# A change to a kernel

A Trainium2 kernel in raw Bass. Each change is traced through the code before it is run; then its result is given, and at the end why.

## The inputs

The reference program's inputs, by name, type and shape:

~~~text
L0_attn_x: float32 [8, 512, 256]
L0_attn_ln_w: float32 [256]
L0_attn_ln_b: float32 [256]
L0_attn_Wq: float32 [256, 256]
L0_attn_Wk: float32 [256, 256]
L0_attn_Wv: float32 [256, 512]
L0_attn_Wg: float32 [256, 512]
L0_attn_g_norm_w: float32 [128]
L0_attn_Wo: float32 [512, 256]
L0_ffn_wqkv: float32 [2, 256, 1536]
L0_ffn_q_scale: float32 [2, 64]
L0_ffn_k_scale: float32 [2, 64]
L0_ffn_wo: float32 [2, 512, 256]
L0_ffn_ln_g: float32 [2, 256]
L0_ffn_ln_b: float32 [2, 256]
L0_ffn_w1: float32 [2, 256, 1364]
L0_ffn_b1: float32 [2, 1364]
L0_ffn_w2: float32 [2, 682, 256]
L0_ffn_b2: float32 [2, 256]
L1_attn_W_DQ: float32 [256, 64]
L1_attn_W_UQ: float32 [64, 256]
L1_attn_W_QR: float32 [64, 128]
L1_attn_W_DKV: float32 [256, 64]
L1_attn_W_UK: float32 [64, 256]
L1_attn_W_UV: float32 [64, 256]
L1_attn_W_KR: float32 [256, 8]
L1_attn_W_O: float32 [256, 256]
L1_ffn_gate_w: float32 [256, 8]
L1_ffn_w1: float32 [8, 256, 1024]
L1_ffn_w2: float32 [8, 1024, 256]
~~~

## The kernel

This version passes the check below. Parts that the changes do not touch are left out, as marked.

~~~python
import concourse.bass as bass
from concourse import mybir
from contextlib import ExitStack
import numpy as np
F32 = mybir.dt.float32
BF16 = mybir.dt.bfloat16
I32 = mybir.dt.int32
ALU = mybir.AluOpType
ACT = mybir.ActivationFunctionType
AX = mybir.AxisListType
P = 128
B, T, D = 8, 512, 256
NT = T // P
DC = D // P
# ... lines 15 to 17 left out
DEPTH, HEADS, DH, WINDOW = 2, 8, 64, 128
INNER = HEADS * DH
HID = 682
HCH = 120
NHC = 6
HSZ = [min(HCH, HID - HCH * c) for c in range(NHC)]
# ... lines 24 to 26 left out
SQ24 = float(np.sqrt(np.float32(LDH + LDR)))
E, F = 8, 1024
# ... lines 29 to 37 stand in the diff
        for t in range(NT):
            j += ([("xT", t + 1)] if t + 1 < NT else []) + [("v", t)]
# ... lines 40 to 91 left out
    at, cols, firsts, before = 0, [], [], []
# ... lines 93 to 102 left out
def build(nc, I, O):
    x_d = I["x"].rearrange("b (t p) c -> b p t c", p=P)
    out_d = O.rearrange("b (t p) c -> (b t) p c", p=P)
    scratch = lambda n, s, dt=F32: nc.dram_tensor(n, s, dt, kind="Internal").ap()
    S = {
        "cur": scratch("cur_s", [B, P, NT, D]),
# ... lines 109 to 124 stand in the diff
    colsA, beforeA = ring(act_jobs(l))
    colsD, beforeD = ring(dve_jobs(l))
    ctx = ExitStack()
    with ctx:
        def sb(name, shape, dt=F32):
            return ctx.enter_context(nc.sbuf_tensor(f"L{l}_{name}", shape, dt))
        def sem(name):
            return ctx.enter_context(nc.semaphore(f"L{l}_{name}"))
# ... lines 133 to 142 left out
        for n, shape in (second if l else first) + both + layer:
# ... lines 144 to 146 left out
        St = sb("St", [P, NT, 2, DH])
        ident = sb("ident", [P, P])
        identb = sb("identb", [P, P], BF16)
        tri = sb("tri", [P, P])
# ... lines 151 to 157 stand in the diff
        z = sb("z", [P, NT, D])
        zT = sb("zT", [P, DC, T])
# ... lines 160 to 168 left out
        at = [0]
# ... lines 170 to 192 left out
        hT = qkT.rearrange("p c n -> p (c n)")[:, 0:NHC * T].rearrange("p (c n) -> p c n", c=NHC)
        gl = v_tm.rearrange("p t n -> p (t n)")[:, 0:2 * T].rearrange("p (b n) -> p b n", b=2)
        at[0] = 0
# ... lines 196 to 205 left out
        at[0] = behind
        aT = view(LG * T).rearrange("p (g n) -> p g n", g=LG)
        if l:
            Vaug = sb("Vaug", [P, NT, LH, 32])
            iota8 = sb("iota8", [P, NT, E])
# ... lines 211 to 217 stand in the diff
            rows_i = sb("rows_i", [P, 2 * NT], I32)
            zero_in = sem("zero_in")
        attn = z
        attnT = zT
        s2 = s_tm
# ... lines 223 to 239 left out
        def bsem(name):
            s = sem(name)
            per_batch.append(s)
            return s
        x_in = bsem("x_in")
# ... lines 245 to 249 left out
        v_step = bsem("v_step")
# ... lines 251 to 262 left out
        stores = bsem("stores")
        arrive = bsem("arrive")
        p_const = sem("p_const")
        go = {e: sem("go_" + e) for e in ("pe", "act", "dve", "pool")}
        if l == 0:
            var_first = sem("var_first")
            rstd_first = sem("rstd_first")
# ... lines 270 to 274 left out
        else:
# ... lines 276 to 278 left out
            kpad = bsem("kpad")
            lexp = bsem("lexp")
# ... lines 281 to 287 stand in the diff
        @block.sync
        def _(sp):
            for n in names:
                sp.dma_start(W[n][:], source[n]).then_inc(loaded, 16)
            if l:
                sp.dma_start(cin[:], S["cur"][0]).then_inc(loaded, 16)
            else:
                sp.dma_start(x_tm[:], x_d[0]).then_inc(loaded, 16)
            for n in others:
                sp.dma_start(W[n][:], source[n]).then_inc(loaded_rest, 16)
# ... lines 298 to 303 stand in the diff
                    sp.dma_start(s_tm[:], S["s"][b]).then_inc(x_in, 16)
                else:
                    sp.wait_ge(norm, NT)
                    sp.dma_start(x_tm[:], x_d[following]).then_inc(next_in, 16)
                for t in range(NT):
                    sp.wait_ge(outD, DJ["wo", t] + 1)
                    sp.dma_start(hB[1:P, t, :], cur[0:P - 1, t, P:D]).then_inc(shifted[t], 16)
                    if t == 0:
                        sp.dma_start(hB[0:1, 0, :], I["zrow"]).then_inc(shifted[t], 16)
                    else:
                        sp.dma_start(hB[0:1, t, :], cur[P - 1:P, t - 1, P:D]).then_inc(shifted[t], 16)
                if l == 0:
                    sp.wait_ge(outD, DJ["w2", NT - 1] + 1)
                    sp.dma_start(S["cur"][b], cur[:]).then_inc(stores, 16)
                    sp.wait_ge(outD, DJ["rout", NT - 1] + 1)
                    sp.dma_start(S["s"][b], s_tm[:]).then_inc(stores, 16)
                    sp.wait_ge(stores, 32)
                else:
# ... lines 322 to 332 stand in the diff
                sp.wait_ge(arrive, 4)
                for s in per_batch:
                    sp.sem_clear(s)
                for g in go.values():
                    sp.sem_inc(g, 1)
            with sp.Fori(0, B - 1) as b:
                batch(b, b + 1)
            batch(B - 1, B - 1)
            if l:
                sp.dma_start(S["count"], counts[:, 0, :]).then_inc(zero_in, 16)
# ... lines 343 to 349 stand in the diff
            def slotA(name):
                k = AJ[name]
                assert k == na[0], (name, k, na[0])
# ... lines 353 to 406 left out
                def values(g):
                    pe.wait_ge(masked, 4 * g + 4)
                    pe.wait_ge(outA, AJ["lv", NT - 1] + 1)
                    ps = slotA(("av", g))
                    for kt, off in enumerate(KEYS):
                        for i in range(4):
                            last = nc.tensor.matmul(ps[32 * i:32 * i + 32, kt * P:T], Vaug[:, kt, 4 * g + i, :],
                                                    Pl[:, g % 2, i, off:off + T - kt * P], start=(kt == 0), stop=(kt == NT - 1))
                    last.then_inc(mmA, 1)
# ... lines 416 to 584 left out
                    project(ps[:, 0:D], lambda c: hT[0:rows[c], c, tile_cols(t)], lambda c: W["w2"][0:rows[c], c, :], NHC).then_inc(mmD, 1)
# ... lines 586 to 613 left out
            def latent_attention():
                for t in range(NT):
                    act.wait_ge(outD, DJ["w2", t] + 1)
                    nc.scalar.activation(z[:, t, :], cur[:, t, :], ACT.Silu).then_inc(fin_silu, 1)
                for t in range(NT):
                    by_channel(("x1T", t), t)
                for t in range(NT):
                    ps = take(("lv", t))
                    nc.scalar.copy(Vaug[:, t, :, 0:LDH], ps[:, 0:D].rearrange("p (h d) -> p h d", h=LH)).then_inc(outA, 1)
                def av(g):
                    ps = take(("av", g))
                    nc.scalar.copy(aT[:, g, :], ps[:, 0:T]).then_inc(outA, 1)
                def pad_keys(g, i):
                    r = slice(32 * i, 32 * i + 32)
                    nc.scalar.copy(Kpad[r, g % 2, i, :], KT[r, g, :]).then_inc(kpad, 1)
                act.wait_ge(outD, DJ["kc", 0] + 1)
                for i in range(4):
                    pad_keys(0, i)
                act.wait_ge(outD, DJ["rt",] + 1)
                nc.scalar.activation(rt[:, 1], rt[:, 0], ACT.Exp).then_inc(a_step, 1)
                for g in range(LG):
                    for i in range(4):
                        act.wait_ge(outD, DJ["sc", 4 * g + i] + 1)
                        ph = Pl[:, g % 2, i, :]
                        nc.scalar.activation(ph, ph, ACT.Exp, scale=1.0 / SQ24).then_inc(lexp, 1)
                        if g < LG - 1:
                            pad_keys(g + 1, i)
                    if g > 0:
                        av(g - 1)
                av(LG - 1)
                for t in range(NT):
                    ps = take(("attnT", t))
                    nc.scalar.copy(attnT[:, :, t * P:(t + 1) * P], ps[:, 0:D].rearrange("p (c n) -> p c n", c=DC)).then_inc(outA, 1)
# ... lines 647 to 722 left out
        def _(pool):
            n = [0]
            def step(ins):
                n[0] += 1
                ins.then_inc(p_const, 1)
                pool.wait_ge(p_const, n[0])
            step(nc.gpsimd.memset(ident[:], 0.0))
            step(nc.gpsimd.affine_select(out=ident[:], in_=ident[:], compare_op=ALU.not_equal, fill=1.0, base=0,
                                         pattern=[[-1, P]], channel_multiplier=1))
            step(nc.gpsimd.tensor_copy(identb[:], ident[:]))
            step(nc.gpsimd.memset(tri[:], 1.0))
            step(nc.gpsimd.affine_select(out=tri[:], in_=tri[:], compare_op=ALU.is_ge, fill=0.0, base=0,
                                         pattern=[[1, P]], channel_multiplier=-1))
            step(nc.gpsimd.memset(maskw[:], 0.0))
            step(nc.gpsimd.affine_select(out=maskw[:, 0, :], in_=maskw[:, 0, :], compare_op=ALU.is_ge, fill=-1e30, base=0,
                                         pattern=[[1, P]], channel_multiplier=-1))
            step(nc.gpsimd.affine_select(out=maskw[:, 1, :], in_=maskw[:, 1, :], compare_op=ALU.is_ge, fill=-1e30, base=0,
                                         pattern=[[-1, P]], channel_multiplier=1))
            step(nc.gpsimd.memset(half[:], -0.5))
            if l:
                for e in range(E):
                    step(nc.gpsimd.memset(iota8[:, :, e:e + 1], float(E - e)))
                    step(nc.gpsimd.memset(region[:, :, e:e + 1], float(e * REG)))
# ... lines 746 to 751 stand in the diff
                step(nc.gpsimd.memset(Vaug[:], 0.0))
# ... lines 753 to 762 left out
            with pool.Fori(0, B) as b:
# ... lines 764 to 779 left out
                if l:
                    norm_scale(0)
                    norm_scale(1)
                    for g in range(LG):
                        pool.wait_ge(outD, DJ["lq", g] + 1)
                        nc.gpsimd.tensor_tensor(QT[:, g, :], rm1[:, g % 2, :], rm2[:, g % 2, :], ALU.add).then_inc(lq_rdy, 1)
                    for h in range(LH):
                        pool.wait_ge(lexp, h + 1)
                        ph = Pl[:, (h // 4) % 2, h % 4, :]
                        nc.gpsimd.tensor_tensor(ph[:, 0:P], ph[:, 0:P], tri[:], ALU.mult)
                        nc.gpsimd.tensor_tensor(ph[:, 512:640], ph[:, 512:640], tri[:], ALU.mult)
                        pair = ph[:, 896:1152].rearrange("p (a n) -> p a n", a=2)
                        nc.gpsimd.tensor_tensor(pair, pair, tri[:].unsqueeze(1).broadcast_to((P, 2, P)), ALU.mult).then_inc(masked, 1)
# ... lines 793 to 803 stand in the diff
                pool.wait_ge(go["pool"], 1)
                pool.sem_clear(go["pool"])
        @block.vector
        def _(dve):
# ... lines 808 to 814 left out
            def step(ins):
                ns[0] += 1
                ins.then_inc(v_step, 1)
                dve.wait_ge(v_step, ns[0])
# ... lines 819 to 860 left out
            def router_ranks():
                ps = take(("rank",))
                rank = ps[:, 0:NT * E].rearrange("p (t e) -> p t e", t=NT)
                total = ps[:, NT * E:2 * NT * E].rearrange("p (t e) -> p t e", t=NT)
                for t in range(NT):
                    step(nc.vector.tensor_tensor(counts[:, t + 1], total[:, t], counts[:, t], ALU.add))
                nc.vector.tensor_tensor(rt[:, 1], rank, counts[:, 0:NT], ALU.add).then_inc(outD, 1)
                dve.wait_ge(outD, DJ["rank",] + 1)
            def router_rows():
                step(nc.vector.tensor_tensor(rt[:, 2], rt[:, 1], region[:], ALU.add))
                for k in range(TOPK):
# ... lines 872 to 877 stand in the diff
                if t == 0:
                    dve.wait_ge(x_in, 32)
                dve.wait_ge(fin_silu, t + 1)
                step(nc.vector.tensor_tensor(z[:, t, :], z[:, t, :], s_tm[:, t, :], ALU.mult))
                nc.vector.tensor_tensor(x_tm[:, t, :], x_tm[:, t, :], z[:, t, :], ALU.add).then_inc(x1_rdy, 1)
                dve.wait_ge(x1_rdy, t + 1)
                ln_stats(t, [x_tm[:, t, :]])
            def latent_attention():
                gated_sum(NT - 1)
                ln_variances()
                dve.wait_ge(rstd, 2)
                for t in range(NT):
                    ln_apply(t, [x_tm[:, t, :]], xn)
# ... lines 891 to 894 left out
                nc.vector.tensor_tensor(rm2[:, 0, :], ps[:, T:2 * T], W["lsin"][:], ALU.mult).then_inc(outD, 1)
# ... lines 896 to 898 left out
                for g in range(LG):
                    ps = take(("kc", g))
                    nc.vector.tensor_tensor(KT[:, g, :], ps[:, 0:T], KrT, ALU.add).then_inc(outD, 1)
# ... lines 902 to 907 left out
                for h in range(LH):
# ... lines 909 to 913 left out
                    ph = Pl[:, g % 2]
# ... lines 915 to 917 left out
                    nc.vector.tensor_scalar(ph[:, i, 512:1024], ps, 80.0, -80.0, ALU.min, ALU.max).then_inc(outD, 1)
                    ps = take(("sc", h))
                    nc.vector.tensor_scalar(ph[:, i, 1024:1280], ps[:, 0:256], 80.0, -80.0, ALU.min, ALU.max).then_inc(outD, 1)
# ... lines 921 to 929 left out
                        router_rows()
# ... lines 931 to 936 stand in the diff
                    nc.vector.tensor_copy(s2[:, t, :], ps[:, 0:D]).then_inc(outD, 1)
            def by_token(g):
                ps = take(("aTM", g))
                pv = ps.rearrange("p (t h d) -> p t h d", t=NT, h=4)
                rg = rd[:, :, 4 * g:4 * g + 4]
                step(nc.vector.reciprocal(rg, pv[:, :, :, LDH]))
                nc.vector.tensor_tensor(attn[:, :, 4 * g * LDH:4 * (g + 1) * LDH].rearrange("p t (h d) -> p t h d", h=4), pv[:, :, :, 0:LDH],
                                        rg.unsqueeze(3).broadcast_to((P, NT, 4, LDH)), ALU.mult).then_inc(outD, 1)
# ... lines 945 to 954 left out
            if l == 0:
                for t in range(NT):
                    nc.vector.bn_stats(stat[:, t, 0, :], x_tm[:, t, :]).then_inc(var_first, 1)
                    dve.wait_ge(var_first, 2 * t + 1)
                    nc.vector.bn_aggr(mv[:, t, :], stat[:, t, 0:1, :]).then_inc(var_first, 1)
                    dve.wait_ge(var_first, 2 * t + 2)
                nc.vector.tensor_scalar(ve[:], mv[:, :, 1], EPS, None, ALU.add).then_inc(var_first, 1)
                dve.wait_ge(rstd_first, 1)
            with dve.Fori(0, B):
                for t in range(0 if l else NT):
                    ln_apply(t, [x_tm[:, t, :]], xn)
                def scale_qk(t):
                    dve.wait_ge(rinv_rdy, t + 1)
                    nc.vector.tensor_tensor(heads(qk[:, t, :], 16), heads(qk[:, t, :], 16), per_head(rinv[:, t, :], DH), ALU.mult).then_inc(qk_rdy, 1)
                for t in range(NT):
                    ps = take(("qk", t))
                    pv = ps[:].rearrange("p (a h d) -> p a h d", a=2, h=8)
                    o1 = qk[:, t, :].rearrange("p (a h d) -> p a h d", a=2, h=8)
                    o2 = rot[:, t % 2, :].rearrange("p (a h d) -> p a h d", a=2, h=8)
                    if t >= 2:
                        dve.wait_ge(rinv_rdy, t - 1)
                    dve.wait_ge(squares, t + 1)
                    nc.vector.tensor_tensor(o1, pv, Ct[:, t].unsqueeze(2).broadcast_to((P, 2, 8, DH)), ALU.mult)
                    for s in range(2):
                        a, b = slice(32 * s, 32 * s + 32), slice(32 * (1 - s), 32 * (1 - s) + 32)
                        nc.vector.tensor_tensor(o2[:, :, :, a], pv[:, :, :, b], St[:, t, :, a].unsqueeze(2).broadcast_to((P, 2, 8, 32)), ALU.mult)
                    nc.vector.tensor_reduce(ssq[:, t, :], heads(sq[:, t % 2, :], 16), AX.X, ALU.add).then_inc(outD, 1)
                    dve.wait_ge(outD, DJ["qk", t] + 1)
                    nc.vector.tensor_scalar(ssq[:, t, :], ssq[:, t, :], 1e-24, None, ALU.max).then_inc(ssq_rdy, 1)
                    if t:
# ... lines 985 to 996 left out
                if l == 0:
                    for t in range(NT):
                        ps = take(("rqk", t))
                        pv = ps[:, 0:512].rearrange("p (h a d) -> p h a d", h=8, a=2)
# ... lines 1001 to 1013 left out
                        nc.vector.tensor_reduce(mx[:, u, :], heads(pA[:, colsA[AJ["S", u]]], 4)[:, :, lo:256], AX.X, ALU.max, negate=True).then_inc(mx_rdy, 1)
# ... lines 1015 to 1100 left out
                for t in range(NT):
                    ps = take(("w2", t))
                    nc.vector.tensor_tensor(cur[:, t, :], ps[:, 0:D], cur[:, t, :], ALU.add).then_inc(outD, 1)
# ... lines 1104 to 1110 left out
                if l == 0:
                    for t in range(NT):
                        ps = take(("rout", t))
                        nc.vector.tensor_tensor(s_tm[:, t, :], ps[:, 0:D], xn[:, t, :], ALU.add).then_inc(outD, 1)
                if l:
                    latent_attention()
# ... lines 1117 to 1135 stand in the diff
        k128 = sb("k128", [P, B * T // P])
        full = sb("full", [P, E, B * T // P])
        tl = sb("tl", [P, E])
        end = sb("end", [P, E + 1])
        jot = sb("jot", [P, NTILES])
        past = sb("past", [P, NTILES, E])
        tmp = sb("tmp", [P, NTILES, E])
        ex = sb("ex", [P, NTILES])
        start = sb("start", [P, NTILES])
# ... lines 1145 to 1183 stand in the diff
            def step(ins):
# ... lines 1185 to 1295 stand in the diff
            def step(ins):
                n[0] += 1
                ins.then_inc(v_step, 1)
                dve.wait_ge(v_step, n[0])
            by_expert = lambda ap: ap.unsqueeze(1).broadcast_to((P, NTILES, E))
            dve.wait_ge(const, 1)
            dve.wait_ge(cl, 16)
            step(nc.vector.tensor_tensor(full[:], cnt[:].unsqueeze(2).broadcast_to((P, E, NK)), k128[:].unsqueeze(1).broadcast_to((P, E, NK)), ALU.is_gt))
            step(nc.vector.tensor_reduce(tl[:], full[:], AX.X, ALU.add))
            step(nc.vector.memset(end[:, 0:1], 0.0))
            for e in range(E):
                step(nc.vector.tensor_tensor(end[:, e + 1:e + 2], end[:, e:e + 1], tl[:, e:e + 1], ALU.add))
            step(nc.vector.tensor_tensor(past[:], jot[:].unsqueeze(2).broadcast_to((P, NTILES, E)), by_expert(end[:, 1:E + 1]), ALU.is_ge))
            step(nc.vector.tensor_reduce(ex[:], past[:], AX.X, ALU.add))
            step(nc.vector.tensor_tensor(tmp[:], past[:], by_expert(tl[:]), ALU.mult))
            step(nc.vector.tensor_reduce(start[:], tmp[:], AX.X, ALU.add))
            step(nc.vector.tensor_tensor(start[:], jot[:], start[:], ALU.subtract))
# ... lines 1313 to 1426 stand in the diff
    ang = (np.arange(T, dtype=f)[:, None] * inv.astype(f)).astype(np.float64)
    gamma = 1.0 - 2.0 ** (-5.0 - np.arange(RH))
# ... lines 1429 to 1439 left out
    base = (hi.astype(np.float64) + 0.4 * DH) / (1.4 * DH)
# ... lines 1441 to 1460 left out
def arrange(a):
    ch = lambda w: np.ascontiguousarray(w.reshape((-1, P) + w.shape[1:]).swapaxes(0, 1))
# ... lines 1463 to 1475 left out
    w2 = np.zeros((HCH, DEPTH, NHC, D), np.float32)
# ... lines 1477 to 1501 left out
    r["w_lWq"] = wq.reshape(LAT, 2, LG, P)
    r["w_lWk"] = wk.reshape(LAT, LG, P)
    r["w_lWkr"] = wkr.reshape(DC, P, 2, P).transpose(1, 2, 0, 3)
# ... lines 1505 to 1512 stand in the diff
    import concourse.bacc as _bacc
    from concourse import mybir as _mybir
# ... lines 1515 to 1518 left out
    ins = {k: nc.dram_tensor(f"in_{k}", v.shape, _mybir.dt.from_np(v.dtype), kind="ExternalInput").ap() for k, v in arrays.items()}
# ... lines 1520 to 1523 left out
~~~

## The check

Each version is built for the chip and then run in the instruction-level simulator with its race detector on. The run must end, and the outputs must be finite and agree with the reference within bounds. A version can fail by a data race, a semaphore race, a deadlock, NaN or inf, wrong values, a read of memory that it has not written, or a refusal by the build. The simulator fills memory that was never written with NaN and refuses most reads of bytes that still belong to an earlier tile.

## Change 1, to the kernel above

~~~diff
--- before.py
+++ after.py
@@ -29,9 +29,10 @@
 FC = F // P
 TOPK = 2
 REG = B * T + P
-NTILES = (B * T * TOPK + E * (P - 1)) // P + 1
-UNROLL = 18
-assert NTILES % UNROLL == 0
+NTILES = (B * T * TOPK + E * (P - 1)) // P
+RW = D + 2
+NW = 3
+NX = 4
 def act_jobs(l):
     if l == 0:
         j = [("xT", 0)]
@@ -109,16 +110,13 @@
         "s": scratch("s_s", [B, P, NT, D]),
         "x1": scratch("x1_s", [B, P, NT, D]),
         "s2": scratch("s2_s", [B, P, NT, D]),
-        "route": scratch("route_s", [B, P, 4, NT]),
         "count": scratch("count_s", [P, E]),
-        "rows": scratch("rows_s", [E * REG + P, D]),
-        "tile": scratch("tile_s", [P, 3, E]),
-        "y": scratch("y_s", [NTILES * P, D]),
+        "rows": scratch("rows_s", [E * REG + P, RW]),
+        "acc": scratch("acc_s", [B * T + P, D]),
     }
     block_layer(nc, I, 0, x_d, S)
     block_layer(nc, I, 1, x_d, S)
-    block_moe(nc, I, S)
-    block_out(nc, S, out_d)
+    block_moe(nc, I, S, out_d)
 def block_layer(nc, I, l, x_d, S):
     AJ = {n: i for i, n in enumerate(act_jobs(l))}
     DJ = {n: i for i, n in enumerate(dve_jobs(l))}
@@ -151,7 +149,7 @@
         maskw = sb("maskw", [P, 2, P], BF16)
         half = sb("half", [P, 16])
         x_tm = sb("x_tm", [P, NT, D])
-        xn = sb("xn", [P, NT, D])
+        xn = sb("xn", [P, NT, RW if l else D])
         cur = sb("cur", [P, NT, D])
         curT = sb("curT", [P, DC, T + 1])
         hB = sb("hB", [P, NT, P])
@@ -211,7 +209,8 @@
             region = sb("region", [P, NT, E])
             before = sb("before", [P, P])
             ones = sb("ones", [P, P])
-            zrows = sb("zrows", [P, D])
+            zrows = sb("zrows", [P, RW])
+            token = sb("token", [P, NT])
             counts = sb("counts", [P, NT + 1, E])
             counts_i = sb("counts_i", [P, E], I32)
             route = sb("route", [P, 4, NT])
@@ -281,7 +280,9 @@
             masked = bsem("masked")
             chosen = bsem("chosen")
             rows_rdy = bsem("rows_rdy")
-            scattered = sem("scattered")
+            weight_rdy = bsem("weight_rdy")
+            first_out = bsem("first_out")
+            scattered = bsem("scattered")
         block = ctx.enter_context(nc.Block())
         names = [n for n in W if n in ("wqkv", "fC", "fS", "qks", "rWo", "rgn")]
         others = [n for n in W if n not in names]
@@ -298,6 +299,8 @@
             sp.wait_ge(const_v, 1)
             if l:
                 sp.dma_start(S["rows"][E * REG:E * REG + P, :], zrows[:]).then_inc(zero_in, 16)
+                sp.dma_start(S["acc"][0:B * T, :].rearrange("(p n) c -> p n c", p=P), zrows[:, 0:D].unsqueeze(1).broadcast_to((P, B * T // P, D))).then_inc(zero_in, 16)
+                sp.dma_start(S["acc"][B * T:B * T + P, :], zrows[:, 0:D]).then_inc(zero_in, 16)
             def batch(b, following):
                 if l:
                     sp.dma_start(x_tm[:], x_d[b]).then_inc(x_in, 16)
@@ -322,11 +325,9 @@
                     sp.dma_start(cin[:], S["cur"][following]).then_inc(next_in, 16)
                     sp.wait_ge(x1_rdy, NT)
                     sp.dma_start(S["x1"][b], x_tm[:]).then_inc(stores, 16)
-                    sp.wait_ge(rows_rdy, 1)
-                    sp.dma_start(S["route"][b], route[:]).then_inc(stores, 16)
                     sp.wait_ge(outD, DJ["lo", NT - 1] + 1)
                     sp.dma_start(S["s2"][b], s2[:]).then_inc(stores, 16)
-                    sp.wait_ge(stores, 16 * 3)
+                    sp.wait_ge(stores, 16 * 2)
                 sp.wait_ge(next_in, 16)
                 if l:
                     sp.wait_ge(x_in, 32)
@@ -343,7 +344,7 @@
                 for e in range(E):
                     end = sp.value_load(counts_i[0:1, e:e + 1], min_val=0, max_val=B * T)
                     sp.dma_start(S["rows"][bass.ds(end + e * REG, P), :], zrows[:]).then_inc(zero_in, 16)
-                sp.wait_ge(zero_in, 16 * (E + 2))
+                sp.wait_ge(zero_in, 16 * (E + 4))
         @block.tensor
         def _(pe):
             na, nd = [0], [0]
@@ -746,6 +747,8 @@
                 step(nc.gpsimd.memset(Kpad, 0.0))
                 step(nc.gpsimd.memset(ones[:], 1.0))
                 step(nc.gpsimd.memset(zrows[:], 0.0))
+                step(nc.gpsimd.iota(zrows[:, D + 1:D + 2].bitcast(I32), [[0, 1]], base=B * T, channel_multiplier=1))
+                step(nc.gpsimd.iota(token[:], [[P, NT]], base=0, channel_multiplier=1, allow_small_or_imprecise_dtypes=True))
                 step(nc.gpsimd.memset(counts[:], 0.0))
                 step(nc.gpsimd.affine_select(out=before[:], in_=ones[:], compare_op=ALU.is_ge, fill=0.0, base=-1,
                                              pattern=[[1, P]], channel_multiplier=-1))
@@ -793,11 +796,13 @@
                         if h % 4 == 3 and h // 4 >= 2:
                             pool.wait_ge(rows_rdy, 1)
                             k = h // 4 - 2
+                            pool.wait_ge(weight_rdy, k + 1)
                             for t in range(NT):
                                 nc.gpsimd.indirect_dma_start(out=S["rows"], out_offset=bass.IndirectOffsetOnAxis(ap=rows_i[:, k * NT + t:k * NT + t + 1], axis=0),
-                                                             in_=xn[:, t, :], in_offset=None).then_inc(scattered, 16)
+                                                             in_=xn[:, t, :], in_offset=None).then_inc(scattered if k else first_out, 16)
                     pool.wait_ge(masked, LH)
-                    pool.wait_ge(scattered, b * (16 * TOPK * NT) + 16 * TOPK * NT)
+                    pool.wait_ge(first_out, 16 * NT)
+                    pool.wait_ge(scattered, 16 * NT)
                 else:
                     pool.wait_ge(rstd, 3)
                 pool.sem_inc(arrive, 1)
@@ -872,6 +877,9 @@
                     step(nc.vector.tensor_tensor(rt[:, 4], rt[:, 2], rt[:, 5 + k], ALU.mult))
                     step(nc.vector.tensor_reduce(route[:, k, :], rt[:, 4], AX.X, ALU.add))
                 nc.vector.tensor_copy(rows_i[:], route[:, 0:2, :].rearrange("p k t -> p (k t)")).then_inc(rows_rdy, 1)
+                nc.vector.tensor_copy(xn[:, :, D + 1:D + 2].bitcast(I32), token[:].unsqueeze(2))
+                nc.vector.tensor_copy(xn[:, :, D:D + 1], route[:, 2, :].unsqueeze(2)).then_inc(weight_rdy, 1)
+                step(nc.vector.tensor_scalar(token[:], token[:], float(T), None, ALU.add))
                 step(nc.vector.tensor_copy(counts[:, 0], counts[:, NT]))
                 step(nc.vector.tensor_copy(counts_i[:], counts[:, 0]))
             def gated_sum(t):
@@ -931,6 +939,8 @@
                     if i == 3 and g >= 2:
                         by_token(g - 2)
                 by_token(LG - 2)
+                dve.wait_ge(first_out, 16 * NT)
+                nc.vector.tensor_copy(xn[:, :, D:D + 1], route[:, 3, :].unsqueeze(2)).then_inc(weight_rdy, 1)
                 by_token(LG - 1)
                 for t in range(NT):
                     ps = take(("lo", t))
@@ -1117,19 +1127,18 @@
                 dve.sem_inc(arrive, 1)
                 dve.wait_ge(go["dve"], 1)
                 dve.sem_clear(go["dve"])
-def block_moe(nc, I, S):
+def block_moe(nc, I, S, out_d):
     ctx = ExitStack()
     with ctx:
         def sb(name, shape, dt=F32):
             return ctx.enter_context(nc.sbuf_tensor("m_" + name, shape, dt))
         def sem(name):
             return ctx.enter_context(nc.semaphore("m_" + name))
-        w1 = sb("w1", [P, E, DC, F])
-        w2 = sb("w2", [P, E, FC, D])
+        w1 = sb("w1", [P, NW, DC * F])
+        w2 = sb("w2", [P, NW, FC * D])
         ident = sb("ident", [P, P])
-        xin = sb("xin", [P, UNROLL, D])
-        xT = sb("xT", [P, 2, DC, P])
-        h = sb("h", [P, 2, F])
+        xin = sb("xin", [P, NX, RW])
+        xT = sb("xT", [P, 2, DC * P])
         hT = sb("hT", [P, 2, F])
         y = sb("y", [P, 2, D])
         cnt = sb("cnt", [P, E])
@@ -1145,39 +1154,38 @@
         row = sb("row", [P, 2, NTILES])
         ex_i = sb("ex_i", [P, NTILES], I32)
         row_i = sb("row_i", [P, NTILES], I32)
-        shift = sb("shift", [P, 3, E])
+        x1 = sb("x1", [P, B, NT * D])
+        s2 = sb("s2", [P, B, NT * D])
+        acc = [sb(f"acc{i}", [P, NT, D]) for i in range(2)]
         ph = [ctx.enter_context(nc.psum_tensor(f"m_ph{i}", [P, F], F32)) for i in range(2)]
-        pt = ctx.enter_context(nc.psum_tensor("m_pt", [P, F], F32))
-        px = ctx.enter_context(nc.psum_tensor("m_px", [P, 512], F32))
-        py = ctx.enter_context(nc.psum_tensor("m_py", [P, 512], F32))
-        wl = [sem(f"wl{e}") for e in range(E)]
-        ready = sem("ready")
+        px = [ctx.enter_context(nc.psum_tensor(f"m_px{i}", [P, 512], F32)) for i in range(2)]
+        py = [ctx.enter_context(nc.psum_tensor(f"m_py{i}", [P, 512], F32)) for i in range(2)]
+        w1_in = [sem(f"w1_in{i}") for i in range(NW)]
+        w2_in = [sem(f"w2_in{i}") for i in range(NW)]
+        x_in = [sem(f"x_in{i}") for i in range(NX)]
         cl = sem("cl")
         const = sem("const")
         p_const = sem("p_const")
         v_step = sem("v_step")
         table = sem("table")
-        t_out = sem("t_out")
-        per_loop = []
-        def bsem(name):
-            s = sem(name)
-            per_loop.append(s)
-            return s
-        xl = [bsem(f"xl{u}") for u in range(UNROLL)]
-        seen = bsem("seen")
-        xt = bsem("xt")
-        xtc = bsem("xtc")
-        up = bsem("up")
-        gel = bsem("gel")
-        tr = bsem("tr")
-        trc = bsem("trc")
-        dn = bsem("dn")
-        yc = bsem("yc")
-        st = [bsem(f"st{i}") for i in range(2)]
-        arrive = bsem("arrive")
-        go = {e: sem("go_" + e) for e in ("pe", "act", "dve")}
+        xt = sem("xt")
+        xtc = sem("xtc")
+        half_up = sem("half_up")
+        up = sem("up")
+        gel = sem("gel")
+        dn = sem("dn")
+        yc = sem("yc")
+        scattered = sem("scattered")
+        kept_in = sem("kept_in")
+        acc_in = [sem(f"acc_in{i}") for i in range(2)]
+        silu = sem("silu")
+        gated = sem("gated")
+        total = sem("total")
+        stored = sem("stored")
         block = ctx.enter_context(nc.Block())
         NK = B * T // P
+        out_v = out_d.rearrange("(b t) p c -> b p t c", t=NT)
+        acc_v = S["acc"][0:B * T, :].rearrange("(b t p) c -> b p t c", t=NT, p=P)
         @block.gpsimd
         def _(pool):
             n = [0]
@@ -1185,111 +1193,111 @@
                 n[0] += 1
                 ins.then_inc(p_const, 1)
                 pool.wait_ge(p_const, n[0])
+            step(nc.gpsimd.iota(k128[:], [[P, NK]], base=0, channel_multiplier=0, allow_small_or_imprecise_dtypes=True))
+            step(nc.gpsimd.iota(jot[:], [[1, NTILES]], base=0, channel_multiplier=0, allow_small_or_imprecise_dtypes=True))
             step(nc.gpsimd.memset(ident[:], 0.0))
-            step(nc.gpsimd.affine_select(out=ident[:], in_=ident[:], compare_op=ALU.not_equal, fill=1.0, base=0,
-                                         pattern=[[-1, P]], channel_multiplier=1))
-            step(nc.gpsimd.iota(k128[:], [[P, NK]], base=0, channel_multiplier=0, allow_small_or_imprecise_dtypes=True))
-            step(nc.gpsimd.iota(shift[:, 1], [[REG, E]], base=0, channel_multiplier=0, allow_small_or_imprecise_dtypes=True))
-            nc.gpsimd.iota(jot[:], [[1, NTILES]], base=0, channel_multiplier=0, allow_small_or_imprecise_dtypes=True).then_inc(const, 1)
-            for e in range(E):
-                pool.wait_ge(wl[e], 32)
-                pool.sem_inc(ready, 1)
+            nc.gpsimd.affine_select(out=ident[:], in_=ident[:], compare_op=ALU.not_equal, fill=1.0, base=0,
+                                    pattern=[[-1, P]], channel_multiplier=1).then_inc(const, 1)
+            for u in range(NTILES):
+                pool.wait_ge(yc, u + 1)
+                if u >= 1:
+                    pool.wait_ge(scattered, 16 * u)
+                nc.gpsimd.indirect_dma_start(out=S["acc"], out_offset=bass.IndirectOffsetOnAxis(ap=xin[:, u % NX, D + 1:D + 2].bitcast(I32), axis=0),
+                                             in_=y[:, u % 2, :], in_offset=None, compute_op=ALU.add).then_inc(scattered, 16)
+            for b in range(B):
+                pool.wait_ge(gated, b + 1)
+                nc.gpsimd.tensor_tensor(x1[:, b, :], x1[:, b, :], s2[:, b, :], ALU.add).then_inc(total, 1)
         @block.sync
         def _(sp):
             sp.dma_start(cnt[:], S["count"]).then_inc(cl, 16)
-            sp.dma_start(w1[:, 0], I["m_w1"][0]).then_inc(wl[0], 16)
-            sp.dma_start(w2[:, 0], I["m_w2"][0]).then_inc(wl[0], 16)
             sp.wait_ge(table, 1)
-            sp.dma_start(S["tile"], shift[:]).then_inc(t_out, 16)
-            with sp.Fori(0, NTILES // UNROLL) as it:
-                for u in range(UNROLL):
-                    r = sp.value_load(row_i[0:1, bass.ds(it * UNROLL + u, 1)], min_val=0, max_val=E * REG)
-                    sp.dma_start(xin[:, u, :], S["rows"][bass.ds(r, P), :]).then_inc(xl[u], 16)
-                for u in range(UNROLL):
-                    sp.wait_ge(yc, u + 1)
-                    sp.dma_start(S["y"][bass.ds((it * UNROLL + u) * P, P), :], y[:, u % 2, :]).then_inc(st[u % 2], 16)
-                for i in range(2):
-                    sp.wait_ge(st[i], 16 * UNROLL // 2)
-                sp.wait_ge(arrive, 3)
-                for s in per_loop:
-                    sp.sem_clear(s)
-                for g in go.values():
-                    sp.sem_inc(g, 1)
-            sp.wait_ge(t_out, 16)
+            def fetch(u):
+                e = sp.value_load(ex_i[0:1, u:u + 1], min_val=0, max_val=E - 1)
+                if u >= NW:
+                    sp.wait_ge(up, u - NW + 1)
+                sp.dma_start(w1[:, u % NW, :], I["m_w1"][bass.ds(e * P, P), :]).then_inc(w1_in[u % NW], 16)
+                r = sp.value_load(row_i[0:1, u:u + 1], min_val=0, max_val=E * REG)
+                if u >= NX:
+                    sp.wait_ge(scattered, 16 * (u - NX + 1))
+                sp.dma_start(xin[:, u % NX, :], S["rows"][bass.ds(r, P), :]).then_inc(x_in[u % NX], 16)
+                if u >= NW:
+                    sp.wait_ge(dn, u - NW + 1)
+                sp.dma_start(w2[:, u % NW, :], I["m_w2"][bass.ds(e * P, P), :]).then_inc(w2_in[u % NW], 16)
+            for u in range(NTILES):
+                fetch(u)
+                if u >= 8 and u % 4 == 0 and u // 4 - 2 < B:
+                    b = u // 4 - 2
+                    sp.dma_start(x1[:, b, :], S["x1"][b].rearrange("p t c -> p (t c)")).then_inc(kept_in, 16)
+                    sp.dma_start(s2[:, b, :], S["s2"][b].rearrange("p t c -> p (t c)")).then_inc(kept_in, 16)
+            sp.wait_ge(scattered, 16 * NTILES)
+            for b in range(B):
+                if b >= 2:
+                    sp.wait_ge(silu, b - 1)
+                sp.dma_start(acc[b % 2][:], acc_v[b]).then_inc(acc_in[b % 2], 16)
+                if b >= 3:
+                    sp.wait_ge(total, b - 2)
+                    sp.dma_start(out_v[b - 3], x1[:, b - 3, :].rearrange("p (t c) -> p t c", t=NT)).then_inc(stored, 16)
+            for b in range(B - 3, B):
+                sp.wait_ge(total, b + 1)
+                sp.dma_start(out_v[b], x1[:, b, :].rearrange("p (t c) -> p t c", t=NT)).then_inc(stored, 16)
+            sp.wait_ge(stored, 16 * B)
         @block.tensor
         def _(pe):
             pe.wait_ge(const, 1)
-            pe.wait_ge(table, 1)
-            with pe.Fori(0, NTILES // UNROLL) as it:
-                e = [None] * UNROLL
-                def transpose_x(u):
-                    pe.wait_ge(xl[u], 16)
-                    if u >= 1:
-                        pe.wait_ge(xtc, u)
-                    for c in range(DC):
-                        last = nc.tensor.transpose(px[:, c * P:(c + 1) * P], xin[:, u, c * P:(c + 1) * P], ident[:])
-                    last.then_inc(xt, 1)
-                transpose_x(0)
-                for u in range(UNROLL + 2):
-                    if u < UNROLL:
-                        e[u] = pe.value_load(ex_i[0:1, bass.ds(it * UNROLL + u, 1)], min_val=0, max_val=E - 1)
-                        pe.wait_ge(ready, e[u] + 1)
-                        pe.sem_inc(seen, 1)
-                        pe.wait_ge(xtc, u + 1)
-                        if u >= 2:
-                            pe.wait_ge(gel, u - 1)
+            def transpose_x(u):
+                pe.wait_ge(x_in[u % NX], 16 * (u // NX + 1))
+                if u >= 2:
+                    pe.wait_ge(xtc, u - 1)
+                for c in range(DC):
+                    last = nc.tensor.transpose(px[u % 2][:, c * P:(c + 1) * P], xin[:, u % NX, c * P:(c + 1) * P], ident[:])
+                last.then_inc(xt, 1)
+            transpose_x(0)
+            for u in range(NTILES + 1):
+                if u < NTILES:
+                    pe.wait_ge(w1_in[u % NW], 16 * (u // NW + 1))
+                    pe.wait_ge(xtc, u + 1)
+                    if u >= 2:
+                        pe.wait_ge(gel, 2 * (u - 1))
+                    for f in range(FC):
                         for c in range(DC):
-                            for n in range(2):
-                                last = nc.tensor.matmul(ph[u % 2][:, n * 512:(n + 1) * 512], xT[:, u % 2, c, :],
-                                                        w1[:, bass.ds(e[u], 1), c, n * 512:(n + 1) * 512],
-                                                        start=(c == 0), stop=(c == DC - 1))
-                        last.then_inc(up, 1)
-                    if u + 1 < UNROLL:
-                        transpose_x(u + 1)
-                    if 1 <= u <= UNROLL:
-                        w = u - 1
-                        pe.wait_ge(gel, w + 1)
-                        if w >= 1:
-                            pe.wait_ge(trc, w)
-                        for c in range(FC):
-                            last = nc.tensor.transpose(pt[:, c * P:(c + 1) * P], h[:, w % 2, c * P:(c + 1) * P], ident[:])
-                        last.then_inc(tr, 1)
-                    if u >= 2:
-                        w = u - 2
-                        pe.wait_ge(trc, w + 1)
-                        if w >= 1:
-                            pe.wait_ge(yc, w)
-                        for c in range(FC):
-                            last = nc.tensor.matmul(py[:, 0:D], hT[:, w % 2, c * P:(c + 1) * P], w2[:, bass.ds(e[w], 1), c, :],
-                                                    start=(c == 0), stop=(c == FC - 1))
-                        last.then_inc(dn, 1)
-                pe.sem_inc(arrive, 1)
-                pe.wait_ge(go["pe"], 1)
-                pe.sem_clear(go["pe"])
+                            last = nc.tensor.matmul(ph[u % 2][:, f * P:(f + 1) * P], w1[:, u % NW, c * F + f * P:c * F + (f + 1) * P],
+                                                    xT[:, u % 2, c * P:(c + 1) * P], start=(c == 0), stop=(c == DC - 1))
+                        if f == FC // 2 - 1:
+                            last.then_inc(half_up, 1)
+                    last.then_inc(up, 1)
+                if u + 1 < NTILES:
+                    transpose_x(u + 1)
+                if u >= 1:
+                    w = u - 1
+                    pe.wait_ge(w2_in[w % NW], 16 * (w // NW + 1))
+                    pe.wait_ge(gel, 2 * (w + 1))
+                    if w >= 2:
+                        pe.wait_ge(yc, w - 1)
+                    for f in range(FC):
+                        last = nc.tensor.matmul(py[w % 2][:, 0:D], hT[:, w % 2, f * P:(f + 1) * P], w2[:, w % NW, f * D:(f + 1) * D],
+                                                start=(f == 0), stop=(f == FC - 1))
+                    last.then_inc(dn, 1)
         @block.scalar
         def _(act):
-            for u in range(UNROLL):
-                act.wait_ge(xl[u], 16)
-            for e in range(1, E):
-                act.dma_start(w1[:, e], I["m_w1"][e]).then_inc(wl[e], 16)
-                act.dma_start(w2[:, e], I["m_w2"][e]).then_inc(wl[e], 16)
-            with act.Fori(0, NTILES // UNROLL):
-                for u in range(UNROLL + 2):
-                    if u < UNROLL:
-                        act.wait_ge(up, u + 1)
-                        if u >= 2:
-                            act.wait_ge(tr, u - 1)
-                        nc.scalar.activation(h[:, u % 2, :], ph[u % 2][:], ACT.Gelu).then_inc(gel, 1)
+            for u in range(NTILES + 1):
+                if u < NTILES:
                     if u >= 2:
-                        w = u - 2
-                        act.wait_ge(dn, w + 1)
-                        if w >= 2:
-                            act.wait_ge(st[w % 2], 16 * (w // 2))
-                        nc.scalar.copy(y[:, w % 2, :], py[:, 0:D]).then_inc(yc, 1)
-                act.wait_ge(yc, UNROLL)
-                act.sem_inc(arrive, 1)
-                act.wait_ge(go["act"], 1)
-                act.sem_clear(go["act"])
+                        act.wait_ge(dn, u - 1)
+                    act.wait_ge(half_up, u + 1)
+                    nc.scalar.activation(hT[:, u % 2, 0:512], ph[u % 2][:, 0:512], ACT.Gelu).then_inc(gel, 1)
+                    act.wait_ge(up, u + 1)
+                    nc.scalar.activation(hT[:, u % 2, 512:F], ph[u % 2][:, 512:F], ACT.Gelu).then_inc(gel, 1)
+                if u >= 1:
+                    w = u - 1
+                    act.wait_ge(dn, w + 1)
+                    if w >= 2:
+                        act.wait_ge(scattered, 16 * (w - 1))
+                    nc.scalar.activation(y[:, w % 2, :], py[w % 2][:, 0:D], ACT.Copy, scale=xin[:, w % NX, D:D + 1]).then_inc(yc, 1)
+            for b in range(B):
+                act.wait_ge(acc_in[b % 2], 16 * (b // 2 + 1))
+                if b >= 2:
+                    act.wait_ge(gated, b - 1)
+                nc.scalar.activation(acc[b % 2][:], acc[b % 2][:], ACT.Silu).then_inc(silu, 1)
         @block.vector
         def _(dve):
             n = [0]
@@ -1313,114 +1321,16 @@
             step(nc.vector.tensor_scalar(row[:, 0], ex[:], float(REG), None, ALU.mult))
             step(nc.vector.scalar_tensor_tensor(out=row[:, 1], in0=start[:], scalar=float(P), in1=row[:, 0], op0=ALU.mult, op1=ALU.add))
             step(nc.vector.tensor_scalar(row_i[:], row[:, 1], float(E * REG), None, ALU.min))
-            step(nc.vector.tensor_scalar(ex_i[:], ex[:], float(E - 1), None, ALU.min))
-            step(nc.vector.tensor_scalar(shift[:, 2], end[:, 0:E], float(P), None, ALU.mult))
-            nc.vector.tensor_tensor(shift[:, 0], shift[:, 2], shift[:, 1], ALU.subtract).then_inc(table, 1)
-            with dve.Fori(0, NTILES // UNROLL):
-                for u in range(UNROLL + 1):
-                    if u < UNROLL:
-                        dve.wait_ge(xt, u + 1)
-                        if u >= 2:
-                            dve.wait_ge(up, u - 1)
-                        nc.vector.tensor_copy(xT[:, u % 2, :, :].rearrange("p c n -> p (c n)"), px[:, 0:D]).then_inc(xtc, 1)
-                    if u >= 1:
-                        w = u - 1
-                        dve.wait_ge(tr, w + 1)
-                        if w >= 2:
-                            dve.wait_ge(dn, w - 1)
-                        nc.vector.tensor_copy(hT[:, w % 2, :], pt[:]).then_inc(trc, 1)
-                dve.wait_ge(trc, UNROLL)
-                dve.sem_inc(arrive, 1)
-                dve.wait_ge(go["dve"], 1)
-                dve.sem_clear(go["dve"])
-def block_out(nc, S, out_d):
-    ctx = ExitStack()
-    with ctx:
-        def sb(name, shape, dt=F32):
-            return ctx.enter_context(nc.sbuf_tensor("o_" + name, shape, dt))
-        def sem(name):
-            return ctx.enter_context(nc.semaphore("o_" + name))
-        NB = 2
-        yk = [sb(f"y{b}", [P, TOPK, NT, D]) for b in range(B)]
-        s = [sb(f"s{i}", [P, NT, D]) for i in range(NB)]
-        x = [sb(f"x{i}", [P, NT, D]) for i in range(NB)]
-        gated = [sb(f"g{i}", [P, NT, D]) for i in range(NB)]
-        shift = sb("shift", [P, 3, E])
-        route = sb("route", [P, B, 4, NT])
-        rows = sb("rows", [P, B, 2 * NT])
-        over = sb("over", [P, B, 2 * NT])
-        step_e = sb("step_e", [P, E])
-        rows_i = sb("rows_i", [P, B, 2 * NT], I32)
-        fetched = [sem(f"in{b}") for b in range(B)]
-        gathered = [sem(f"gath{b}") for b in range(B)]
-        tables_in = sem("tables_in")
-        v_step = sem("v_step")
-        rows_rdy = sem("rows_rdy")
-        mixed = sem("mixed")
-        gate = sem("gate")
-        sums = sem("sum")
-        stored = [sem(f"st{i}") for i in range(NB)]
-        block = ctx.enter_context(nc.Block())
-        out_v = out_d.rearrange("(b t) p c -> b p t c", t=NT)
-        @block.sync
-        def _(sp):
-            sp.dma_start(shift[:], S["tile"]).then_inc(tables_in, 16)
-            sp.dma_start(route[:], S["route"].rearrange("b p k t -> p b k t")).then_inc(tables_in, 16)
-            for b in range(B + NB):
-                if b >= NB:
-                    sp.wait_ge(sums, b - NB + 1)
-                    sp.dma_start(out_v[b - NB], x[b % NB][:]).then_inc(stored[b % NB], 16)
-                if b < B:
-                    if b >= NB:
-                        sp.wait_ge(stored[b % NB], 16 * (b // NB))
-                    sp.dma_start(s[b % NB][:], S["s2"][b]).then_inc(fetched[b], 16)
-                    sp.dma_start(x[b % NB][:], S["x1"][b]).then_inc(fetched[b], 16)
-            for i in range(NB):
-                sp.wait_ge(stored[i], 16 * B // NB)
-        @block.gpsimd
-        def _(pool):
-            pool.wait_ge(rows_rdy, 1)
+            nc.vector.tensor_scalar(ex_i[:], ex[:], float(E - 1), None, ALU.min).then_inc(table, 1)
+            for u in range(NTILES):
+                dve.wait_ge(xt, u + 1)
+                if u >= 2:
+                    dve.wait_ge(up, u - 1)
+                nc.vector.tensor_copy(xT[:, u % 2, :], px[u % 2][:, 0:D]).then_inc(xtc, 1)
+            dve.wait_ge(kept_in, 32 * B)
             for b in range(B):
-                for k in range(TOPK):
-                    for t in range(NT):
-                        nc.gpsimd.indirect_dma_start(out=yk[b][:, k, t, :], out_offset=None, in_=S["y"],
-                                                     in_offset=bass.IndirectOffsetOnAxis(ap=rows_i[:, b, k * NT + t:k * NT + t + 1], axis=0))\
-                            .then_inc(gathered[b], 16)
-        @block.scalar
-        def _(act):
-            for b in range(B):
-                act.wait_ge(mixed, b + 1)
-                nc.scalar.activation(gated[b % NB][:], yk[b][:, 0], ACT.Silu).then_inc(gate, 1)
-        @block.vector
-        def _(dve):
-            n = [0]
-            def step(ins):
-                n[0] += 1
-                ins.then_inc(v_step, 1)
-                dve.wait_ge(v_step, n[0])
-            dve.wait_ge(tables_in, 32)
-            step(nc.vector.tensor_tensor(step_e[:, 1:E], shift[:, 0, 1:E], shift[:, 0, 0:E - 1], ALU.subtract))
-            step(nc.vector.tensor_scalar(rows[:], route[:, :, 0:2, :].rearrange("p b k t -> p b (k t)"), shift[:, 0, 0:1], None, ALU.add))
-            for e in range(1, E):
-                step(nc.vector.tensor_scalar(over[:], route[:, :, 0:2, :].rearrange("p b k t -> p b (k t)"), float(e * REG), step_e[:, e:e + 1], ALU.is_ge, ALU.mult))
-                step(nc.vector.tensor_tensor(rows[:], rows[:], over[:], ALU.add))
-            nc.vector.tensor_copy(rows_i[:], rows[:]).then_inc(rows_rdy, 1)
-            def mix(b):
-                dve.wait_ge(gathered[b], 16 * TOPK * NT)
-                for t in range(NT):
-                    step(nc.vector.tensor_scalar(yk[b][:, 0, t, :], yk[b][:, 0, t, :], route[:, b, 2, t:t + 1], None, ALU.mult))
-                for t in range(NT):
-                    last = nc.vector.scalar_tensor_tensor(out=yk[b][:, 0, t, :], in0=yk[b][:, 1, t, :], scalar=route[:, b, 3, t:t + 1], in1=yk[b][:, 0, t, :],
-                                                          op0=ALU.mult, op1=ALU.add)
-                last.then_inc(mixed, 1)
-            mix(0)
-            for b in range(B):
-                if b + 1 < B:
-                    mix(b + 1)
-                dve.wait_ge(gate, b + 1)
-                dve.wait_ge(fetched[b], 32)
-                step(nc.vector.tensor_tensor(gated[b % NB][:], gated[b % NB][:], s[b % NB][:], ALU.mult))
-                nc.vector.tensor_tensor(x[b % NB][:], x[b % NB][:], gated[b % NB][:], ALU.add).then_inc(sums, 1)
+                dve.wait_ge(silu, b + 1)
+                nc.vector.tensor_tensor(s2[:, b, :], s2[:, b, :], acc[b % 2][:].rearrange("p t c -> p (t c)"), ALU.mult).then_inc(gated, 1)
 def tables():
     f = np.float32
     inv = 1.0 / 10000.0 ** (np.arange(0, RDK, 2, dtype=np.float64) / RDK)
@@ -1505,8 +1415,8 @@
     r["w_lWv"] = a["L1_attn_W_UV"]
     r["w_lWo"] = ch(a["L1_attn_W_O"])
     r["w_gw"] = ch(a["L1_ffn_gate_w"])
-    r["m_w1"] = np.stack([ch(w) for w in a["L1_ffn_w1"]], 0)
-    r["m_w2"] = np.stack([ch(w) for w in a["L1_ffn_w2"]], 0)
+    r["m_w1"] = np.concatenate([ch(w).reshape(P, DC * F) for w in a["L1_ffn_w1"]], 0)
+    r["m_w2"] = np.concatenate([ch(w).reshape(P, FC * D) for w in a["L1_ffn_w2"]], 0)
     return r
 def kernel(**inputs):
     import numpy as _np
~~~

### Trace

1. Diff, in order.
- Constants: `NTILES` drops its `+ 1`; `RW = D + 2`, `NW = 3` and `NX = 4` are new; `UNROLL` goes.
- Scratch: `route`, `tile`, `y` go; `rows` widens to 258 columns; `acc` [4224, 256] is new.
- Layer 1: `xn` and `zrows` widen, `token` is new; `weight_rdy` and `first_out` are added and `scattered` is now cleared per batch.
- Sync: two `acc` zeroing DMAs; the `route` store goes; `stores` and `zero_in` counts change.
- Pool: two iotas; scatters gated by `weight_rdy`, split over `first_out` and `scattered`.
- Vector: writes token and weight columns of `xn`, advances `token`.
- `block_moe`: weights streamed per tile, hidden computed transposed, accumulating scatter to `acc`, and a tail with `x1`, `s2`, `acc[0..1]`, `silu`, `gated`, `total`. `block_out` goes.
- `arrange`: expert weights concatenated on rows.

2. Tile count. B*T*TOPK = 8192 and E*(P-1) = 1016, sum 9208, over 128 is 71 (71.9). The sum of ceil(n_e/128) cannot exceed 71, so every real tile is covered. A spare tile has ex = 8 and `row_i` clamps to E*REG, the zrows block.

3. `zero_in`. DMAs: rows tail, acc main, acc tail, `S["count"]`, then E = 8 pads: 12. The wait is 16*(E+4) = 192, which agrees. `stores` carries x1 and s2, 32, matching `16 * 2`.

4. Can the weight column change under a scatter? Pool at h=11 (k=0) waits `weight_rdy` 1, issues four scatters on `first_out`; Vector does `dve.wait_ge(first_out, 16 * NT)`, 64, before copying `route[:, 3, :]`, then raises `weight_rdy` to 2. Pool at h=15 waits for 2. The full 64 means all four DMAs landed. Pool waits for both 64s before `arrive`, so the clears come after. Could the new Vector wait lock up? Pool raises `masked` for h=11 before its scatters, and those need only `rows_rdy` and `weight_rdy` 1, both issued in `router_rows`. No cycle.

5. Token column. `token` starts at 128t+p and gains 512 per batch; the copy into `bitcast(I32)` stores integers, and the plain DMA carries the bits. In Vector's program order the increment follows the copy that reads it. Pad rows carry 4096+p and weight 0, as `iota(..., base=B * T, channel_multiplier=1)` comes after the zrows memset. Are indices unique in one tile? One expert sees a token once, and at most 128 consecutive pads follow, so yes; this meets the Trainium skill's DMA rule on repeated scatter indices. Largest index 4223 < 4224.

6. `ln_apply` and other users of `xn` in layer 1 are left out; whether they slice to D cannot be read here.

7. Space in `block_moe`: w1 24 KiB, w2 24 KiB, x1 and s2 32 KiB each, acc 8 KiB, hT 8 KiB, the rest under 20 KiB: far below 208 KiB. PSUM: two ph of two banks, two px, two py: 8 banks exactly.

8. Up projection. `ph[u % 2][:, f * P:...]` takes lhsT [128 channels, 128 F columns] and rhs [128 channels, 128 tokens], so the output is hidden by token. Each f group closes (c=0, c=1) before the next start clears that bank's bits, so no open sum is lost. `half_up` fires at f=3, the end of bank 0; Scalar then reads 0:512 while TensorE writes bank 1. The PSUM rule in the Trainium skill forbids sharing a bank, and these differ.

9. Pipeline slots. u=0: no reuse waits. u=2: ph[0] waits gel 2 (tile 0), px[0] waits xtc 1, xT[0] waits up 1, hT[0] waits dn 1. u=4: xin[0] waits scattered 16 (tile 0), which follows yc 1, hence Scalar's scale read and TensorE's transpose. u=3: w1[0] waits up 1, w2[0] waits dn 1. u=70: w1[1] waits up 68 (tile 67), xin[2] waits scattered 1072 (tile 66). y[w%2] at w=2 waits scattered 16; py[0] at w=2 waits yc 1. Each names the exact earlier tenant.

10. Deadlock? TensorE iteration u needs xtc u+1, from x of tile u; SP's fetch(u) needs scattered tile u-4 and dn of tile u-3, made in TensorE iteration u-2. Scalar iteration u needs dn u-1, then later dn u; TensorE issues the latter after gel 2u, already posted. No cycle appears.

11. Accumulating scatter. Pool waits `scattered` 16*u before scatter u, so one read-modify-write is in flight and no other DMA fills that count. It is SWDGE, where accumulate is allowed. `kept_in`: u=8,12,...,36 gives b=0..7, 16 DMAs, 256 = 32*B.

12. Tail, by hand. SP: acc load b goes to `acc[b % 2]`, after `if b >= 2: sp.wait_ge(silu, b - 1)`. Scalar applies Silu in place on acc[b%2], raises `silu`. Vector waits `silu` b+1 and then reads acc[b%2] in `nc.vector.tensor_tensor(s2[:, b, :], s2[:, b, :], acc[b % 2][:]...)`, raising `gated`.
At b=2 SP waits only silu ≥ 1, the completion of Silu on acc[0]. That same increment releases Vector's read of acc[0] for batch 0. So the DMA write of acc[0] (batch 2) and Vector's read of acc[0] (batch 0) are both released by silu 1.

13. Does another wait order them? `total` is first waited by SP at b=3, after the b=3 load; at b=2 SP has not waited on `gated` or `total`. Scalar's `act.wait_ge(gated, b - 1)` guards its own Silu at b=2, but the DMA was issued before it and does not consult Scalar. Vector may even still sit at `kept_in` when silu 1 arrives.
Middle trip b=4: SP has total ≥ 1 and silu ≥ 3; Scalar's Silu(2) followed gated ≥ 1. Vector's read for batch 2 needs gated ≥ 3, which neither implies. Last trip b=7: silu ≥ 6 and total ≥ 4 imply at most gated 4; gated 6 is needed. The gap is on every reuse.

14. Other tail places. `acc_in[b%2]` cannot be refilled before Silu(b) consumed it. Store of x1 follows `total`. Pool's read of s2 follows `gated`.

15. Weighing. The layer changes and tile pipeline hold on the printed lines; the unseen `ln_apply` leaves a small build risk. The unordered pair on `acc[0]`, SP's second-lap load against Vector's multiply, exists on every schedule. A race detector should report it at b=2, before any value comparison. Forecast: data race.

Verdict before the run: it fails with a data race (chance of passing: 8 in 100).

### Result

The version failed with a semaphore race.

~~~text
SemaphoreRace: Pool (I-3480) drains, which waits for semaphore $183  to reach 512, the software DGE's count for the DMAs it queued on it, but the semaphore is at 0 after being decremented or cleared without a dma_reset: on hardware Pool is still waiting (dma_reset the semaphore before clearing it).
~~~

## Trying a fix

Pool's drain wants 512 on $183, the software DGE's running total, but finds 0. Per batch, Pool puts four scatters on `first_out` and four on `scattered`, 64 each. Over eight batches either totals 512, so $183 is one of these two. The change made both `bsem`, so SP's `sp.sem_clear(s)` zeroes them after `arrive`, without a `dma_reset`. The kernel before kept `scattered` outside `per_batch` and waited for `b`-dependent totals. Both semaphores need that treatment. On Vector the loop index needs a name other than `b`, which a slice overwrites; clearing less is simpler than resetting queues. `m_scattered` is never cleared. Separately, steps 12 and 13 find SP's `acc` reload unordered with Vector's multiply; it needs `gated`, not `silu`.

~~~diff
--- before.py
+++ after.py
@@ -282,6 +282,6 @@
             rows_rdy = bsem("rows_rdy")
             weight_rdy = bsem("weight_rdy")
-            first_out = bsem("first_out")
-            scattered = bsem("scattered")
+            first_out = sem("first_out")
+            scattered = sem("scattered")
         block = ctx.enter_context(nc.Block())
         names = [n for n in W if n in ("wqkv", "fC", "fS", "qks", "rWo", "rgn")]
@@ -802,6 +802,6 @@
                                                              in_=xn[:, t, :], in_offset=None).then_inc(scattered if k else first_out, 16)
                     pool.wait_ge(masked, LH)
-                    pool.wait_ge(first_out, 16 * NT)
-                    pool.wait_ge(scattered, 16 * NT)
+                    pool.wait_ge(first_out, b * (16 * NT) + 16 * NT)
+                    pool.wait_ge(scattered, b * (16 * NT) + 16 * NT)
                 else:
                     pool.wait_ge(rstd, 3)
@@ -940,5 +940,5 @@
                         by_token(g - 2)
                 by_token(LG - 2)
-                dve.wait_ge(first_out, 16 * NT)
+                dve.wait_ge(first_out, trip * (16 * NT) + 16 * NT)
                 nc.vector.tensor_copy(xn[:, :, D:D + 1], route[:, 3, :].unsqueeze(2)).then_inc(weight_rdy, 1)
                 by_token(LG - 1)
@@ -971,5 +971,5 @@
                 nc.vector.tensor_scalar(ve[:], mv[:, :, 1], EPS, None, ALU.add).then_inc(var_first, 1)
                 dve.wait_ge(rstd_first, 1)
-            with dve.Fori(0, B):
+            with dve.Fori(0, B) as trip:
                 for t in range(0 if l else NT):
                     ln_apply(t, [x_tm[:, t, :]], xn)
@@ -1233,5 +1233,5 @@
             for b in range(B):
                 if b >= 2:
-                    sp.wait_ge(silu, b - 1)
+                    sp.wait_ge(gated, b - 1)
                 sp.dma_start(acc[b % 2][:], acc_v[b]).then_inc(acc_in[b % 2], 16)
                 if b >= 3:
~~~

Neither scatter semaphore is cleared now, so both end at 512 and batch b waits for 64b + 64, on Pool and Vector alike. `trip` is bound before `latent_attention` is called. For batch b in the tail, `gated` at b - 1 orders the reload after the multiply of batch b - 2, without a cycle. The risks are a register-valued wait on Vector, left-out users of the widened `xn`, and a fault in the expert stage that the stop in layer 1 hid. Chance of passing: 77 in 100.

The patched version passed the check.

The pass confirms the patched version under the simulator; it was not run on a chip. The patch cures the drain fault and gives up the per-batch clearing of `first_out` and `scattered`. The `gated` hunk was not tested alone, so no run proves the race on `acc`. That order is needed by the code, and it ends the overlap of SP's reload with Vector's multiply two batches earlier.

## Why change 1 failed

The deciding rule comes from the message: a semaphore that software-DGE DMAs increment needs a `dma_reset` before it is cleared, even when every DMA has landed. Before the change, `scattered = sem("scattered")` kept it off the list that SP clears, so its value and the queue's count grew together. The message says that on hardware Pool is still waiting, which would be a hang there; it was not run on a chip.

The trace in hindsight. Step 4 went wrong. It checked that Pool waits for both 64s before `arrive` and stopped at "so the clears come after". It took a clear ordered after every landing to be harmless, and never asked what else keeps a count on a DMA semaphore.

The diff showed the risk, and step 1 even listed it: `scattered` is "now cleared per batch", and its wait lost the term that grows with `b`. Multiplying one batch's 64 by 8 batches and comparing with the value after the last clear would have exposed it.

Steps 12 and 13 describe a separate race on `acc[b % 2]`, and their counts hold on recount. The failing run stopped without showing it, and the patched version waits for `gated` there, so no run confirms it. Step 15 ranked it first, though layer 1's clears precede the tail of `block_moe`. Its statement that the layer changes hold on the printed lines was false and repeats the error of step 4.

To carry over. When a change clears or decrements a semaphore that GpSimd-issued DMAs increment, in a loop or outside one, check for a `dma_reset` before it, and compare the total queued with the value left at Pool's drain. Ordering the clear after the DMAs' completion does not satisfy this check.
